# A change to a kernel

A Trainium2 kernel in raw Bass. Each change is traced through the code before it is run; then its result is given, and at the end why.

## The inputs

The reference program's inputs, by name, type and shape:

~~~text
x: float32 [2, 512, 512]
ctx_1024: float32 [2, 8192, 512]
mask_SxS2_bk0: bool [512, 8192]
L0_xattn_Wq: float32 [512, 512]
L0_xattn_bq: float32 [512]
L0_xattn_Wk: float32 [512, 512]
L0_xattn_bk: float32 [512]
L0_xattn_Wv: float32 [512, 512]
L0_xattn_bv: float32 [512]
L0_attn_W_dq: float32 [512, 128]
L0_attn_W_uq: float32 [128, 512]
L0_attn_W_dkv: float32 [512, 128]
L0_attn_W_uk: float32 [128, 512]
L0_attn_W_uv: float32 [128, 512]
L0_attn_W_o: float32 [512, 512]
L0_ffn_sim_matrix: float32 [512, 16]
L0_ffn_gates: float32 [16]
L0_ffn_q_proj: float32 [16, 512, 128]
L0_ffn_k_proj: float32 [16, 512, 128]
L0_ffn_v_proj: float32 [16, 512, 128]
L0_ffn_o_proj: float32 [16, 128, 512]
~~~

## The kernel

This version passes the check below. Parts that the changes do not touch are left out, as marked.

~~~python
from contextlib import ExitStack
import concourse.bass as bass
from concourse import mybir
F32 = mybir.dt.float32
F32R = mybir.dt.float32r
I32 = mybir.dt.int32
U8 = mybir.dt.uint8
ALU = mybir.AluOpType
ACT = mybir.ActivationFunctionType
AX = mybir.AxisListType
P = 128
B, S, D = 2, 512, 512
KEYS = 8192
NT = B * S // P
QT = S // P
DC = D // P
KB = 512
NB = KEYS // KB
# ... lines 19 to 21 left out
E, H = 16, 128
EPS = 1e-5
BIG = 1e30
LOWEST = -3e38
XSCALE = float(D) ** -0.5
class Mem:
    def __init__(self, nc, ctx, used=None):
        self.nc, self.ctx, self.used = nc, ctx, used
    def sb(self, name, shape, dt=F32):
        return self.ctx.enter_context(self.nc.sbuf_tensor(name, shape, dt))
    def sem(self, name):
        if self.used is None:
            return self.ctx.enter_context(self.nc.semaphore(name))
        self.used.append(self.nc.alloc_semaphore(name=name))
        return self.used[-1]
# ... lines 37 to 50 left out
def cross_attention(nc, T, io):
    with ExitStack() as ctx:
        m = Mem(nc, ctx, T["front_sems"])
        ps, x, ident, acc = T["ps"], T["x"], T["ident"], T["acc"]
# ... lines 55 to 71 left out
        bias = m.sb("mask_bias", [P, QT, KB])
# ... lines 73 to 75 left out
        rmax = m.sb("rmax", [P, NT])
        shift, corr, rsum = (m.sb(n, [P, NT, NB + 1]) for n in ("shift", "corr", "rsum"))
# ... lines 78 to 94 left out
        pool_step, dve_step = m.sem("a_pool_step"), m.sem("a_dve_step")
# ... lines 96 to 105 left out
        turned = [m.sem(f"ctx_turned{s}") for s in range(B)]
        split = [m.sem(f"ctx_split{s}") for s in range(B)]
# ... lines 108 to 111 left out
        p_ready, corr_ready = m.sem("p_ready"), m.sem("corr_ready")
        pt_ready, pthi_ready, ptlo_ready = m.sem("pt_ready"), m.sem("pt_hi_ready"), m.sem("pt_lo_ready")
        pv_ready, acc_done, l_step = m.sem("pv_ready"), m.sem("acc_done"), m.sem("l_step")
        SCORE, PT, PV, TURN = 0, 2, 4, 6
# ... lines 116 to 134 left out
        def tile(t):
            return slice(t * P, (t + 1) * P)
        with nc.Block() as block:
            @block.sync
            def _(sp):
                for s in range(B):
                    sp.sem_inc(ctx_in[s], 16)
                sp.sem_inc(mblk_in, 16)
                for i, n in enumerate(("bq", "bk")):
                    sp.dma_start(brow[i * DC:(i + 1) * DC], io[n].rearrange("(c p) -> c p", p=P)).then_inc(b_in, 16)
                xs = io["x"].rearrange("b (t p) d -> b p t d", p=P)
                for i, n in enumerate(("Wq", "Wk")):
                    sp.dma_start(wraw[:, i], io[n].rearrange("(c p) e -> p c e", p=P)).then_inc(w_in[i], 16)
                for b in range(B):
                    sp.dma_start(x[:, b * QT:(b + 1) * QT], xs[b]).then_inc(x_in[b], 16)
                for t in range(QT):
                    sp.dma_start(mask_rows[t], io["mask"].rearrange("(t p) k -> t p k", p=P)[t]).then_inc(mask_in[t], 16)
                sp.dma_start(T["latent"][:, 0:DC], io["Wv"].rearrange("(c p) e -> p c e", p=P)).then_inc(wv_in, 16)
                sp.dma_start(bv[:], io["bv"].rearrange("(a d) -> a d", a=1).to_broadcast([P, D])).then_inc(bv_in, 16)
                context = io["ctx"].rearrange("s (b k p) d -> s b p k d", k=KC, p=P)
                masks = io["mask"].rearrange("(t p) (b k) -> b p t k", p=P, k=KB)
                def load(r):
                    b = sp.value_load(live[0:1, bass.ds(r, 1)], min_val=0, max_val=NB - 1)
                    first = isinstance(r, int) and r == 0
                    for s in range(B):
                        if not first:
                            sp.wait_ge(turned[s], r * DC + DC)
                            apart(sp, T["waited"])
                            sp.wait_ge(split[s], r * 2 + 2)
                            apart(sp, T["waited"])
                        sp.dma_start(raw[:, s], context[s, b]).then_inc(ctx_in[s], 16)
                        if s == 0:
                            if not first:
                                sp.wait_ge(bias_ready, r * QT)
                                apart(sp, T["waited"])
                            sp.dma_start(mask[:], masks[b]).then_inc(mblk_in, 16)
                count = blocks(sp)
                load(0)
                load(1)
                sp.wait_ge(wv_split, 1 + DC)
                for i, n in enumerate(("dq", "dkv")):
                    sp.dma_start(T["dqkv"][:, i], io[n].rearrange("(c p) e -> p c e", p=P)).then_inc(T["weights_in"], 16)
                for n in ("uq", "uk", "uv"):
                    sp.dma_start(T[n][:], io[n]).then_inc(T["weights_in"], 16)
                taken(sp, count, load)
                for done in (*ctx_in, mblk_in):
                    sp.wait_ge(done, count * 16 + 32)
                    apart(sp, T["waited"])
            @block.gpsimd
            def _(pool):
# ... lines 185 to 225 left out
                def step(r):
                    first = isinstance(r, int)
# ... lines 228 to 252 left out
            def _(pe):
# ... lines 254 to 296 left out
                def query(i):
                    half, j = divmod(i, DC)
# ... lines 299 to 381 left out
                def step(r):
                    first = isinstance(r, int)
# ... lines 384 to 416 left out
            def _(act):
# ... lines 418 to 434 left out
                def query_hi(i):
                    half, j = divmod(i, DC)
                    act.wait_ge(g_ready, i + 1)
                    act.activation(ghi[:, j, half * 512:half * 512 + 512], ps[:, GB + i % 2], ACT.Identity,
                                   bias=wgcol[:, j:j + 1], scale=1.0).then_inc(g_hi, 1)
# ... lines 440 to 464 left out
                def probs(r, u):
                    act.wait_ge(shift_ready, r * NT + u + 1)
                    act.activation(p[:, u % 2], p[:, u % 2], ACT.Exp, bias=shift[:, u, bass.ds(r, 1)], scale=1.0,
                                   accum_out=rsum[:, u, bass.ds(r, 1)]).then_inc(p_ready, 1)
                    act.activation(corr[:, u, bass.ds(r, 1)], shift[:, u, bass.ds(r - 1, 1)], ACT.Exp,
                                   bias=shift[:, u, bass.ds(r, 1)], scale=-1.0).then_inc(corr_ready, 1)
# ... lines 471 to 474 left out
                def step(r):
                    first = isinstance(r, int)
# ... lines 477 to 494 left out
            def _(dve):
# ... lines 496 to 549 left out
                def query_lo(i):
                    half, j = divmod(i, DC)
# ... lines 552 to 622 left out
                def row_max(r, u):
# ... lines 624 to 628 left out
                    dve.tensor_tensor_reduce(out=p[:, u % 2], in0=ps[:, SCORE + u % 2], in1=bias[:, u % QT],
                                             scale=1.0, scalar=LOWEST, op0=ALU.add, op1=ALU.max,
                                             accum_out=rmax[:, u:u + 1]).then_inc(score_read, 1)
# ... lines 632 to 638 left out
                def accumulate(r, u):
# ... lines 640 to 643 left out
                    dve.scalar_tensor_tensor(out=acc[:, u % NT], in0=acc[:, u % NT], scalar=corr[:, u % NT, bass.ds(back, 1)],
                                             in1=ps[:, PV + u % 2], op0=ALU.mult, op1=ALU.add).then_inc(acc_done, 1)
                def constants():
                    dve.wait_ge(c_turned, 1)
                    step_(dve.tensor_reduce(c[:], ps[:, PV + 1, 0:2 * NT].rearrange("p (t a) -> p t a", a=2), AX.X, ALU.add))
                    dve.tensor_scalar(c[:], c[:], bb[:, 0:1], XSCALE, ALU.add, ALU.mult).then_inc(c_read, 1)
                def step(r):
                    first = isinstance(r, int)
                    for u in range(NT):
# ... lines 653 to 655 left out
                        if first and u == 1:
                            constants()
                        if u >= 1 or not first:
                            probs_lo(r, u - 1)
                        if u >= 2 or not first:
# ... lines 661 to 666 left out
                dve.wait_ge(state_set, 3)
                taken(dve, count, step)
                probs_lo(count + 1, -1)
                accumulate(count + 1, -2)
# ... lines 671 to 677 stand in the diff
    UNITS = [(b, g) for b in range(B) for g in range(3)]
    PARTS = (((0, 0, 0),), ((1, 512, 0),), ((3, 896, 0), (2, 1024, P)))
    SPAN = ((0, 512), (512, 384), (896, 384))
    COLUMN = {kt: at for part in PARTS for kt, at, _ in part}
    NU = len(UNITS)
    RING, XRING = 3, 3
    LOADS = 3 * 16
    NS = NH // 2 * B
    Q3 = 3 * H
# ... lines 687 to 692 left out
    GROUPS = [(which, c, half) for c in range(DC) for half in range(2) for which in range(2)]
# ... lines 694 to 699 left out
    with ExitStack() as ctx:
        m = Mem(nc, ctx)
        ps, x, ident, acc = T["ps"], T["x"], T["ident"], T["acc"]
        seen, lsum, linv, scale = (m.sb(n, [P, NT]) for n in ("seen", "lsum", "linv", "scale"))
# ... lines 704 to 716 left out
        with ExitStack() as in_heads:
            g = Mem(nc, in_heads)
            tri, closed_r, ident_r = g.sb("tri", [P, S]), g.sb("closed", [P, P], F32R), g.sb("ident_twice", [P, 2, P], F32R)
            rmax, sums_all, inv_all = g.sb("head_max", [P, 2, NT]), g.sb("head_sums", [P, P]), g.sb("head_sums_inv", [P, P])
# ... lines 721 to 723 left out
        qkT = m.sb("head_qkT", [P, 4, DC, B * S], F32R)
        oThi, oTlo = qkT[:, 0], qkT[:, 1]
        xnhi, xnlo = qkT[:, 2], qkT[:, 3]
        with ExitStack() as in_heads:
# ... lines 728 to 737 left out
            pT = [g.sb(f"head_probsT{i}", [P, B, 1280])[:] for i in range(RING - 1)]
            mrow = [[g.sb(f"max_row_{h}{j}", [NT, P], F32R) for h in ("hi", "lo")] for j in range(2)]
        T["ohi"], T["olo"] = m.sb("O_hi", [P, E, D], F32R), m.sb("O_lo", [P, E, D], F32R)
# ... lines 741 to 751 left out
        dve_step, pool_step = m.sem("c_dve_step"), m.sem("c_pool_step")
        a_turned, a_hi, a_lo, v_ready, x_ready = (m.sem(n) for n in ("a_turned", "a_hi", "a_lo", "wv_ready", "x1_ready"))
# ... lines 754 to 765 left out
        unit_ready, p_ready = m.sem("unit_ready"), m.sem("hp_ready")
        pv_ready, o_copied, l_copied, o_split = m.sem("hpv_ready"), m.sem("ho_copied"), m.sem("hl_copied"), m.sem("o_split")
# ... lines 768 to 775 left out
        turned, hi_ready, lo_ready = m.sem("xn3_turned"), m.sem("xn3_hi"), m.sem("xn3_lo")
# ... lines 777 to 780 left out
        raw_in = [m.sem(f"expert_in{j}") for j in range(2)]
        split = [m.sem(f"expert_split{j}") for j in range(2)]
        y_ready, y_added = m.sem("y_ready"), m.sem("y_added")
        A_TURN, AV, X_TURN, LAT = 0, 2, 4, 6
# ... lines 785 to 790 stand in the diff
            return slice(t * P, (t + 1) * P)
        def rows_(a):
            return a.unsqueeze(2).to_broadcast([P, NT, E])
        def cols_(a):
            return a.unsqueeze(1).to_broadcast([P, NT, E])
        with nc.Block() as block:
            @block.sync
            def _(sp):
                def load(h):
                    c, j = divmod(h, HC)
                    sp.wait_ge(qk_lo, (c + 1) * PER)
                    if h >= HC:
                        sp.wait_ge(unit_ready, (h - HC + 1) * NU)
                    at = slice(j * DK, (j + 1) * DK)
                    for i, src in enumerate((qkT[at, 0:4:2, c], qkT[at, 0:4:3, c], qkT[at, 1:3, c])):
                        sp.dma_start(qk3[j][i * DK:(i + 1) * DK].bitcast(F32), src.bitcast(F32)).then_inc(qk_in[j], 16)
                for j in range(2):
                    sp.sem_inc(split[j], 4)
                sp.dma_start(sim[:], io["sim"].rearrange("(c p) e -> p c e", p=P)).then_inc(g_in, 16)
                sp.dma_start(gates[:], io["gates"].rearrange("(a e) -> a e", a=1).to_broadcast([P, E])).then_inc(g_in, 16)
                sp.wait_ge(a_turned, NT)
                sp.dma_start(wraw, io["Wo"].rearrange("(c p) e -> p c e", p=P)).then_inc(wo_in, 16)
                def spread(c):
                    sp.wait_ge(inv_ready, c + 1)
                    if c >= 1:
                        sp.wait_ge(o_split, B * c)
                    at = slice(c * HC * NT, (c + 1) * HC * NT)
                    sp.dma_start(inv_rows[at], inv_all[at]).then_inc(inv_out, 16)
                    sp.wait_ge(inv_out, 16 * (c + 1))
                    for j in range(HC):
                        h = c * HC + j
                        row = inv_rows[h * NT:(h + 1) * NT].rearrange("(a t) r -> a (t r)", a=1)
                        sp.dma_start(oT[j * DK:(j + 1) * DK, SPREAD_IN[c]], row.to_broadcast([DK, B * S])).then_inc(spread_in, 16)
                for h in range(NH):
                    load(h)
                    if h in (10, 14):
                        spread((h - 10) // 4)
                spread(2)
                sp.wait_ge(pv_ready, NS)
                qkv = [io[n].rearrange("e (c p) h -> e p c h", p=P) for n in ("qp", "kp", "vp")]
                with sp.Fori(1, E // 2 + 1) as r:
                    for j in range(2):
                        e = r * 2 + (j - 2)
                        sp.wait_ge(split[j], r * 4)
                        apart(sp, T["waited"])
                        for n in range(3):
                            sp.dma_start(raw[j][:, :, n], qkv[n][e]).then_inc(raw_in[j], 16)
# ... lines 838 to 843 stand in the diff
                def max_rows(h):
                    j = h % HC
                    pool.wait_ge(max_lo, h + 1)
# ... lines 847 to 850 left out
                for n, n_ in enumerate(("uq", "uk", "uv")):
                    pool.tensor_copy(lhi_w[n], T[n_]).then_inc(w_split, 1)
                    pool.wait_ge(w_split, 2 * n + 1)
                    pool.tensor_tensor(llo_w[n], T[n_], lhi_w[n].bitcast(F32), ALU.subtract).then_inc(w_split, 1)
                pool.memset(eps[:], EPS).then_inc(eps_set, 1)
                link(pool.memset(tri[:], 0.0))
                pool.affine_select(out=tri[:, S - P:S], in_=tri[:, S - P:S], compare_op=ALU.is_ge, fill=-BIG, base=0,
                                   pattern=[[-1, P]], channel_multiplier=1).then_inc(tri_set, 1)
                pool.wait_ge(tri_set, 1)
                pool.tensor_copy(closed_r[:], tri[:, S - P:S]).then_inc(tri_set, 1)
                pool.tensor_copy(ident_r[:], ident[:].unsqueeze(1).to_broadcast([P, 2, P])).then_inc(tri_set, 1)
                pool.iota(rev_i[:], pattern=[[-1, E]], base=E, channel_multiplier=0).then_inc(rev_set, 1)
# ... lines 863 to 865 left out
                pool.tensor_tensor(simsq[:], sim[:], sim[:], ALU.mult).then_inc(simsq_ready, 1)
                pool.tensor_copy(simh[:, :, 0], sim[:]).then_inc(sim_split, 1)
                pool.wait_ge(sim_split, 1)
                pool.tensor_tensor(simh[:, :, 1], sim[:], simh[:, :, 0].bitcast(F32), ALU.subtract).then_inc(sim_split, 1)
# ... lines 870 to 874 left out
                def sums(s):
                    pair, b = divmod(s, B)
# ... lines 877 to 882 left out
                def normalise(c, b):
# ... lines 884 to 887 left out
                    pool.tensor_tensor(oTlo[:, c, side(b)], oT[:, c, side(b)], oThi[:, c, side(b)].bitcast(F32),
                                       ALU.subtract).then_inc(o_split, 1)
# ... lines 890 to 899 left out
                with pool.Fori(1, E // 2 + 1) as r:
                    for j in range(2):
# ... lines 902 to 905 left out
                        pool.wait_ge(y_added, r * U + (j * NT - NT))
                        apart(pool, T["waited"])
                        raw_j = raw[j][:].rearrange("p c n h -> p c (n h)")
                        pool.tensor_copy(whi[j], raw_j).then_inc(split[j], 1)
                        pool.wait_ge(split[j], r * 4 + 1)
                        pool.tensor_tensor(wlo[j], raw_j, whi[j].bitcast(F32), ALU.subtract).then_inc(split[j], 1)
                        pool.tensor_copy(T["ohi"][:, bass.ds(e, 1)], oraw[:].unsqueeze(1)).then_inc(split[j], 1)
# ... lines 913 to 918 stand in the diff
                def turn_acc(t):
                    if t >= 2:
                        pe.wait_ge(a_lo, t - 1)
                    for d in range(DC):
                        ins = pe.transpose(ps[:, A_TURN + t % 2, d * P:(d + 1) * P], acc[:, t, d * P:(d + 1) * P], ident[:])
                    ins.then_inc(a_turned, 1)
                def attended(t):
                    pe.wait_ge(a_lo, t + 1)
                    if t >= 2:
                        pe.wait_ge(x_ready, t - 1)
# ... lines 929 to 942 left out
                def latent(i):
                    half, which = divmod(i, 2)
                    pe.wait_ge(x_copied, (half + 1) * QT)
# ... lines 946 to 952 left out
                def group(n):
                    which, c, half = GROUPS[n]
# ... lines 955 to 984 left out
                def unit(h, u):
                    j, (b, g) = h % HC, UNITS[u]
                    if u == 0:
                        pe.wait_ge(max_in[j], (h // HC + 1) * 32)
                    n = h * NU + u
                    if n >= 3:
                        pe.wait_ge(p_ready, n - 2)
                    for kt, _, col in PARTS[g]:
                        wide, k0 = S - kt * P, b * S + kt * P
                        pe.matmul(ps[:, UNIT + g, col:col + wide], qk3[j][:, 1, k0:k0 + P], qk3[j][:, 0, k0:k0 + wide],
                                  start=col == 0, stop=False, skip_group_check=True)
                    n = len(PARTS[g])
                    pe.matmul(ps[:, UNIT + g, 0:n * P], closed_r[:], ident_r[:, 0:n].rearrange("p n q -> p (n q)"), start=False,
                              stop=True, skip_group_check=True).then_inc(unit_ready, 1)
# ... lines 999 to 1045 left out
                for k in range(NH + 2):
                    def rows(*ts):
# ... lines 1048 to 1104 left out
                def expert(r, n):
                    j, t = divmod(n, NT)
                    if t == 0:
                        pe.wait_ge(split[j], r * 4 + 2)
                    pe.wait_ge(y_added, r * U + (n + 1 - NT))
                    i = 0
                    for d in range(DC):
                        for a, b in ((xnhi, whi), (xnlo, whi), (xnhi, wlo)):
                            ins = pe.matmul(ps[:, YBANK[t], 0:Q3], a[:, d, tile(t)], b[j][:, d], start=i == 0,
                                            stop=i == 3 * DC - 1)
                            i += 1
                    ins.then_inc(y_ready, 1)
# ... lines 1117 to 1143 left out
                expert(1, 1)
# ... lines 1145 to 1147 left out
                expert(1, 2)
# ... lines 1149 to 1152 left out
                expert(1, 3)
# ... lines 1154 to 1160 left out
                pe.wait_ge(lo_ready, NT)
                expert(1, 4)
                expert(1, 5)
                expert(1, 6)
# ... lines 1165 to 1173 stand in the diff
                    act.wait_ge(a_turned, t + 1)
                    if t >= 2:
                        act.wait_ge(v_ready, t - 1)
                    act.copy(aThi[:, t % 2], ps[:, A_TURN + t % 2].rearrange("p (c r) -> p c r", c=DC)).then_inc(a_hi, 1)
                def columns(t):
                    act.wait_ge(x_turned, t + 1)
                    act.copy(xnT[:, :, t * P:(t + 1) * P], ps[:, X_TURN + t % 2].rearrange("p (c r) -> p c r", c=DC)).then_inc(x_copied, 1)
                def latent_hi(i):
                    half, which = divmod(i, 2)
                    act.wait_ge(l_ready, i + 1)
                    act.copy(lhi[:, which, side(half)], ps[:, LAT + i % 2]).then_inc(lhi_ready, 1)
                def group_hi(n):
                    which, c, half = GROUPS[n]
                    act.wait_ge(qk_ready, n + 1)
                    act.copy(qkT[:, 2 * which, c, side(half)], ps[:, GBANK[n]]).then_inc(qk_hi, 1)
                def val_copy(t):
                    act.wait_ge(val_ready, t + 1)
                    act.copy(v[:, t], ps[:, LAT + t % 2]).then_inc(val_copied, 1)
                def max_high(h):
# ... lines 1193 to 1195 left out
                    act.activation(mrow[h % 2][0][:], ps[0:NT, TURN, 0:P], ACT.Copy, scale=-1.0).then_inc(max_hi, 1)
                def probs(h, u):
                    b, g = UNITS[u]
                    at, n = SPAN[g]
                    act.wait_ge(unit_ready, h * NU + u + 1)
# ... lines 1201 to 1203 left out
                def outputs(s):
                    pair, b = divmod(s, B)
# ... lines 1206 to 1210 left out
                def late_high(s):
                    pair, b = divmod(s, B)
# ... lines 1213 to 1215 left out
                def sums(s):
                    pair = s // B
# ... lines 1218 to 1276 left out
                act.copy(colsq[:], ps[:, COLSQ, 0:E]).then_inc(colsq_copied, 1)
# ... lines 1278 to 1287 left out
                act.wait_ge(colsq_copied, 2)
                act.activation(norm_e, colsq[:], ACT.Sqrt).then_inc(norm_ready, 1)
                act.wait_ge(sq_ready, NT)
                act.activation(norm_n, rowsq, ACT.Sqrt).then_inc(norm_ready, 1)
# ... lines 1292 to 1297 stand in the diff
                link(dve.tensor_scalar(seen[:], T["m_run"][:], -0.5 * BIG, None, ALU.is_gt))
                link(dve.tensor_tensor(lsum[:], T["l_run"][:], seen[:], ALU.mult))
                link(dve.reciprocal(linv[:], lsum[:]))
                link(dve.tensor_tensor(scale[:], linv[:], seen[:], ALU.mult))
                def acc_lo(t):
                    dve.wait_ge(a_hi, t + 1)
                    dve.tensor_tensor(aTlo[:, t % 2], ps[:, A_TURN + t % 2].rearrange("p (c r) -> p c r", c=DC),
                                      aThi[:, t % 2].bitcast(F32), ALU.subtract).then_inc(a_lo, 1)
                def add(t):
                    dve.wait_ge(v_ready, t + 1)
                    dve.scalar_tensor_tensor(out=x[:, t], in0=ps[:, AV + t % 2], scalar=scale[:, t:t + 1], in1=x[:, t],
                                             op0=ALU.mult, op1=ALU.add).then_inc(x_ready, 1)
                    dve.wait_ge(x_ready, t + 1)
                    link(dve.bn_stats(stats[:, t, :], x[:, t, :]))
                    link(dve.bn_aggr(mv[:, t, :], stats[:, t, :]))
                    dve.tensor_scalar(varp[:, t:t + 1], mv[:, t, 1:2], EPS, None, ALU.add).then_inc(var_ready, 1)
                def normed(t):
                    dve.wait_ge(std_ready, t + 1)
                    link(dve.reciprocal(rstd[:, t:t + 1], std[:, t:t + 1]))
                    if t >= XRING:
                        dve.wait_ge(x_turned, t - XRING + 1)
                    dve.tensor_scalar(xn[:, t % XRING], x[:, t], mv[:, t, 0:1], rstd[:, t:t + 1], ALU.subtract,
                                      ALU.mult).then_inc(xn_ready, 1)
                def latent_lo(i):
                    half, which = divmod(i, 2)
# ... lines 1323 to 1325 left out
                def group_lo(n):
                    which, c, half = GROUPS[n]
# ... lines 1328 to 1330 left out
                def row_max(h, t):
# ... lines 1332 to 1335 left out
                    dve.tensor_tensor_reduce(out=ps[:, ROW + t % 2, 0:n], in0=ps[:, ROW + t % 2, 0:n], in1=tri[:, S - n:S],
                                             scale=1.0, scalar=LOWEST, op0=ALU.add, op1=ALU.max,
                                             accum_out=rmax[:, h % 2, t:t + 1]).then_inc(row_read, 1)
# ... lines 1339 to 1372 left out
                def late(s):
                    pair, b = divmod(s, B)
# ... lines 1375 to 1436 left out
                link(dve.tensor_tensor(sel1, sel1, rows_(idle), ALU.mult))
# ... lines 1438 to 1440 left out
                link(dve.tensor_scalar(on, on, BIG, -BIG, ALU.mult, ALU.add))
                link(dve.tensor_tensor(g_on, g_on, on, ALU.add))
                link(dve.tensor_reduce(gmax, g_on, AX.X, ALU.max))
                dve.tensor_tensor(key, g_on, rows_(gmax), ALU.subtract).then_inc(x_asked, 1)
                dve.wait_ge(x_exp, 1)
                link(dve.tensor_reduce(gsum, ex, AX.X, ALU.add))
                link(dve.reciprocal(ginv, gsum))
                link(dve.tensor_tensor(w[:], ex, rows_(ginv), ALU.mult))
                def add_expert(r, n):
                    j, t = divmod(n, NT)
                    dve.wait_ge(y_added, r * U + (n + 1 - NT))
                    dve.wait_ge(y_ready, r * U + (n + 1))
                    dve.scalar_tensor_tensor(out=y[:, t], in0=ps[:, YBANK[t], 0:Q3], scalar=w[:, t, bass.ds(r * 2 + (j - 2), 1)],
                                             in1=y[:, t], op0=ALU.mult, op1=ALU.add).then_inc(y_added, 1)
                for t in range(NT):
                    dve.wait_ge(y_ready, U + t + 1)
# ... lines 1457 to 1654 stand in the diff
        T = {"ps": ctx.enter_context(nc.psum_tensor("ps", [P, 8, 512], F32))}
        T["x"] = m.sb("x", [P, NT, D])
        T["ident"] = m.sb("ident", [P, P])
        T["ones"] = m.sb("ones", [P, P])
# ... lines 1659 to 1663 left out
        T["w"], T["y"] = m.sb("w", [P, NT, E]), T["acc"][:, :, 0:3 * H]
        with ExitStack() as late:
            m = Mem(nc, late)
            T["m_run"], T["l_run"] = m.sb("m_run", [P, NT]), m.sb("l_run", [P, NT])
            with ExitStack() as until_experts:
                T["latent"] = Mem(nc, until_experts).sb("latent_weights", [P, 5, D])
            with ExitStack() as until_experts:
                T["latent_lo"] = Mem(nc, until_experts).sb("latent_weights_lo", [P, 5, D], F32R)
            T["raw1"], T["oraw"] = m.sb("expert_raw1", [P, DC, 3, H]), m.sb("expert_out_raw", [P, D])
            T["gate_words"] = m.sb("gate_words", [P, D])
            T["dqkv"] = T["latent"][:, 0:2].rearrange("p i (c e) -> p i c e", e=DCQ)
            T["uq"], T["uk"], T["uv"] = (T["latent"][:, 2 + i] for i in range(3))
# ... lines 1676 to 1683 stand in the diff
        "sim": "L0_ffn_sim_matrix", "gates": "L0_ffn_gates", "qp": "L0_ffn_q_proj", "kp": "L0_ffn_k_proj",
        "vp": "L0_ffn_v_proj", "op": "L0_ffn_o_proj"}
def kernel(**inputs):
    import numpy as _np
# ... lines 1688 to 1691 left out
    arrays, io = {}, {}
    for name, key in _INS.items():
# ... lines 1694 to 1696 left out
        io[name] = nc.dram_tensor(f"in_{name}_dram", a.shape, dt, kind="ExternalInput").ap()
    out = nc.dram_tensor("out_dram", (B, S, D), _mybir.dt.from_np(_np.dtype("float32")), kind="ExternalOutput").ap()
    program(nc, io, out)
    r = _run(nc, [arrays], core_ids=[0])
    return r.results[0]["out_dram"]
~~~

## The check

Each version is built for the chip and then run in the instruction-level simulator with its race detector on. The run must end, and the outputs must be finite and agree with the reference within bounds. A version can fail by a data race, a semaphore race, a deadlock, NaN or inf, wrong values, a read of memory that it has not written, or a refusal by the build. The simulator fills memory that was never written with NaN and refuses most reads of bytes that still belong to an earlier tile.

## Change 1, to the kernel above

~~~diff
--- before.py
+++ after.py
@@ -671,7 +671,188 @@
                 accumulate(count + 1, -1)
                 dve.wait_ge(shift_ready, count * NT + NT)
                 dve.tensor_tensor(m_run[:].unsqueeze(2), c[:].unsqueeze(2), shift[:, :, bass.ds(count, 1)], ALU.subtract)
-def attention_and_experts(nc, T, io):
+def expert_attention(m, T, y_added, out):
+    SC = float(H) ** -0.5
+    ASIDE = 4
+    NA = E // ASIDE
+    ROUNDS = NT + 3
+    ps, x, ident, w, y = T["ps"], T["x"], T["ident"], T["w"], T["y"]
+    qkT, p, pT, rmax, nb, rsum, rinv, o, ohi, olo, aside, aside_sum = T["attention"]
+    dve_step = m.sem("g_dve_step")
+    qk_turned, qk_copied = m.sem("qk_turned"), m.sem("qk_copied")
+    s_ready, r_ready, nb_ready, p_ready = m.sem("ys_ready"), m.sem("yr_ready"), m.sem("ynb_ready"), m.sem("yp_ready")
+    pt_ready, pt_copied, pv_ready, o_ready = m.sem("ypt_ready"), m.sem("ypt_copied"), m.sem("ypv_ready"), m.sem("yo_ready")
+    o_turned, o_hi, o_lo = m.sem("yo_turned"), m.sem("yo_hi"), m.sem("yo_lo")
+    unit_ready, added, set_aside, aside_added = (m.sem(n) for n in ("o_unit_ready", "unit_added", "set_aside", "aside_added"))
+    x_ready, stored = m.sem("x3_ready"), m.sem("stored")
+    SCORE, TURN, PT, PV, UNIT = 0, 2, 3, 4, 5
+    QK = ((5, 4), (5, 6))
+    ALL = (E + 2) * NT
+    BESIDE = (("tile", 4), ("qk", 0), ("tile", 5), (0, 0), ("tile", 6), (1, 0), (1, 1), ("tile", 7), (2, 1), (2, 2), ("qk", 1),
+              (2, 0), (3, 2), (3, 3), (3, 0), (3, 1), (4, 2), (4, 0), (4, 1), (4, 3))
+    UNITS = [(2 * pair + i, e) for pair in range(NT // 2) for e in range(E) for i in range(2)]
+    by_act = [e % ASIDE == 1 for t, e in UNITS]
+    acts = [sum(by_act[:n + 1]) for n in range(len(UNITS))]
+    dves = [n + 1 - a for n, a in enumerate(acts)]
+    def schedule(tile, turned, round_, unit):
+        for what, n in BESIDE:
+            if what == "tile":
+                tile(n)
+            elif what == "qk":
+                turned(n)
+            else:
+                round_(what, n)
+        rest = [(i, part) for i in range(5, ROUNDS) for part in range(4)]
+        for n in range(len(UNITS)):
+            unit(n)
+            if n % 4 == 2 and rest:
+                round_(*rest.pop(0))
+    def sync(sp):
+        rows = out.rearrange("b (t p) d -> (b t) p d", p=P)
+        for t in range(NT):
+            sp.wait_ge(x_ready, t + 1)
+            sp.dma_start(rows[t], x[:, t]).then_inc(stored, 16)
+        sp.wait_ge(stored, 16 * NT)
+    def tensor(pe, tile):
+        def turn_qk(b):
+            for which in range(2):
+                pe.wait_ge(y_added, ALL - NT + (b + 1) * QT)
+                for k in range(QT):
+                    ins = pe.transpose(ps[:, QK[b][which], k * P:(k + 1) * P], y[:, b * QT + k, which * H:(which + 1) * H], ident[:])
+                ins.then_inc(qk_turned, 1)
+        def round_(i, part):
+            if part == 0 and i < NT:
+                b = i // QT
+                if i % QT == 0:
+                    pe.wait_ge(qk_copied, 2 * b + 2)
+                if i >= 2:
+                    pe.wait_ge(p_ready, i - 1)
+                if i == 1:
+                    pe.wait_ge(y_added, ALL - NT + 5)
+                pe.matmul(ps[:, SCORE + i % 2], qkT[:, 0, i * P:(i + 1) * P], qkT[:, 1, b * S:(b + 1) * S],
+                          start=True, stop=True).then_inc(s_ready, 1)
+            if part == 1 and 1 <= i <= NT:
+                u = i - 1
+                pe.wait_ge(p_ready, u + 1)
+                if u >= 1:
+                    pe.wait_ge(pt_copied, u)
+                for k in range(QT):
+                    ins = pe.transpose(ps[:, PT, k * P:(k + 1) * P], p[:, u % 2, k * P:(k + 1) * P], ident[:])
+                ins.then_inc(pt_ready, 1)
+            if part == 2 and 2 <= i <= NT + 1:
+                u = i - 2
+                pe.wait_ge(pt_copied, u + 1)
+                if u >= 1:
+                    pe.wait_ge(o_ready, u)
+                for k in range(QT):
+                    ins = pe.matmul(ps[:, PV, 0:H], pT[:, u % 2, k * P:(k + 1) * P],
+                                    y[:, (u // QT) * QT + k, 2 * H:3 * H], start=k == 0, stop=k == QT - 1)
+                ins.then_inc(pv_ready, 1)
+            if part == 3 and i >= 3:
+                u = i - 3
+                pe.wait_ge(o_ready, u + 1)
+                if u >= 1:
+                    pe.wait_ge(o_lo, u)
+                pe.transpose(ps[:, TURN, 0:P], o[:, u], ident[:]).then_inc(o_turned, 1)
+        def unit(n):
+            t, e = UNITS[n]
+            if e == 0:
+                pe.wait_ge(o_lo, t + 1)
+                pe.wait_ge(qk_copied, 2 * B)
+            if n >= 3:
+                if by_act[n - 3]:
+                    pe.wait_ge(set_aside, acts[n - 3])
+                else:
+                    pe.wait_ge(added, dves[n - 3])
+            for i, (a, b) in enumerate(((ohi, T["ohi"]), (olo, T["ohi"]), (ohi, T["olo"]))):
+                ins = pe.matmul(ps[:, UNIT + n % 3], a[:, t], b[:, e], start=i == 0, stop=i == 2)
+            ins.then_inc(unit_ready, 1)
+        schedule(tile, turn_qk, round_, unit)
+    def scalar(act):
+        def copy_qk(b):
+            for which in range(2):
+                act.wait_ge(qk_turned, 2 * b + which + 1)
+                act.copy(qkT[:, which, b * S:(b + 1) * S], ps[:, QK[b][which]]).then_inc(qk_copied, 1)
+        def round_(i, part):
+            if part == 0 and i < NT:
+                act.wait_ge(nb_ready, i + 1)
+                if i >= 2:
+                    act.wait_ge(pt_ready, i - 1)
+                act.activation(p[:, i % 2], ps[:, SCORE + i % 2], ACT.Exp, bias=nb[:, i:i + 1], scale=SC,
+                               accum_out=rsum[:, i:i + 1]).then_inc(p_ready, 1)
+            if part == 1 and 1 <= i <= NT:
+                u = i - 1
+                act.wait_ge(pt_ready, u + 1)
+                if u >= 2:
+                    act.wait_ge(pv_ready, u - 1)
+                act.copy(pT[:, u % 2], ps[:, PT]).then_inc(pt_copied, 1)
+            if part == 3 and i >= 3:
+                u = i - 3
+                act.wait_ge(o_turned, u + 1)
+                act.copy(ohi[:, u], ps[:, TURN, 0:P]).then_inc(o_hi, 1)
+        def unit(n):
+            t, e = UNITS[n]
+            if by_act[n]:
+                act.wait_ge(unit_ready, n + 1)
+                if t >= 2 and e == 1:
+                    act.wait_ge(aside_added, (t - 1) * (NA - 1))
+                act.activation(aside[:, t % 2, e // ASIDE], ps[:, UNIT + n % 3], ACT.Copy,
+                               scale=w[:, t, e:e + 1]).then_inc(set_aside, 1)
+        schedule(lambda t: None, copy_qk, round_, unit)
+    def gpsimd(pool):
+        def unit(n):
+            t, e = UNITS[n]
+            if by_act[n] and e >= ASIDE:
+                k, i = e // ASIDE, t % 2
+                pool.wait_ge(set_aside, acts[n])
+                if k == 1:
+                    if t >= 2:
+                        pool.wait_ge(x_ready, t - 1)
+                    pool.tensor_tensor(aside_sum[:, i], aside[:, i, 0], aside[:, i, 1], ALU.add).then_inc(aside_added, 1)
+                else:
+                    pool.wait_ge(aside_added, (t - i) * (NA - 1) + 2 * (k - 2) + i + 1)
+                    pool.tensor_tensor(aside_sum[:, i], aside_sum[:, i], aside[:, i, k], ALU.add).then_inc(aside_added, 1)
+        schedule(lambda t: None, lambda b: None, lambda i, part: None, unit)
+    def vector(dve, tile):
+        last_add = {}
+        def round_(i, part):
+            if part == 0 and i < NT:
+                dve.wait_ge(s_ready, i + 1)
+                dve.tensor_reduce(rmax[:, i:i + 1], ps[:, SCORE + i % 2], AX.X, ALU.max).then_inc(dve_step, 1)
+                dve.wait_ge(dve_step, i + 1)
+                dve.tensor_scalar(nb[:, i:i + 1], rmax[:, i:i + 1], -SC, None, ALU.mult).then_inc(nb_ready, 1)
+            if part == 2 and 2 <= i <= NT + 1:
+                u = i - 2
+                dve.wait_ge(p_ready, u + 1)
+                dve.reciprocal(rinv[:, u:u + 1], rsum[:, u:u + 1]).then_inc(r_ready, 1)
+                dve.wait_ge(r_ready, u + 1)
+                dve.wait_ge(pv_ready, u + 1)
+                dve.tensor_scalar(o[:, u], ps[:, PV, 0:H], rinv[:, u:u + 1], None, ALU.mult).then_inc(o_ready, 1)
+            if part == 3 and i >= 3:
+                u = i - 3
+                dve.wait_ge(o_hi, u + 1)
+                dve.tensor_tensor(olo[:, u], ps[:, TURN, 0:P], ohi[:, u].bitcast(F32), ALU.subtract).then_inc(o_lo, 1)
+        def other_experts(t):
+            dve.wait_ge(added, last_add[t])
+            dve.wait_ge(aside_added, (t - t % 2) * (NA - 1) + 2 * (NA - 2) + t % 2 + 1)
+            dve.tensor_tensor(x[:, t], x[:, t], aside_sum[:, t % 2], ALU.add).then_inc(x_ready, 1)
+        def unit(n):
+            t, e = UNITS[n]
+            if not by_act[n]:
+                dve.wait_ge(unit_ready, n + 1)
+                if e > 0:
+                    dve.wait_ge(added, last_add[t])
+                dve.scalar_tensor_tensor(out=x[:, t], in0=ps[:, UNIT + n % 3], scalar=w[:, t, e:e + 1], in1=x[:, t],
+                                         op0=ALU.mult, op1=ALU.add).then_inc(added, 1)
+                last_add[t] = dves[n]
+            if e == 3 and t % 2 and t >= 3:
+                other_experts(t - 3)
+                other_experts(t - 2)
+        schedule(tile, lambda b: None, round_, unit)
+        other_experts(NT - 2)
+        other_experts(NT - 1)
+    return sync, tensor, scalar, gpsimd, vector
+def attention_and_experts(nc, T, io, out):
     HC = P // DK
     SC = float(DK) ** -0.5
     AHEAD = 2
@@ -785,6 +966,8 @@
         ROW, UNIT, TURN, PV = 0, 2, 5, 6
         X3_TURN, LOGITS, COLSQ = 6, 2, 5
         halves = ((0, 0), (1, 0), (0, 1))
+        attend = expert_attention(m, T, y_added, out)
+        attend_sync, attend_tensor, attend_scalar, attend_gpsimd, attend_vector = attend
         def side(half):
             return slice(half * S, half * S + S)
         def tile(t):
@@ -838,6 +1021,7 @@
                         sp.wait_ge(split[1 - j], r * 4 + 4 * j)
                         apart(sp, T["waited"])
                         sp.dma_start(oraw[:], io["op"][e]).then_inc(raw_in[j], 16)
+                attend_sync(sp)
             @block.gpsimd
             def _(pool):
                 link = chained(pool, pool_step)
@@ -913,6 +1097,7 @@
                         pool.wait_ge(split[j], r * 4 + 3)
                         pool.tensor_tensor(T["olo"][:, bass.ds(e, 1)], oraw[:].unsqueeze(1),
                                            T["ohi"][:, bass.ds(e, 1)].bitcast(F32), ALU.subtract).then_inc(split[j], 1)
+                attend_gpsimd(pool)
             @block.tensor
             def _(pe):
                 pe.sem_inc(y_ready, U)
@@ -1165,9 +1350,12 @@
                 pe.wait_ge(logits_read, 1)
                 for n in range(7, U):
                     expert(1, n)
-                with pe.Fori(2, E // 2 + 1) as r:
+                with pe.Fori(2, E // 2) as r:
                     for n in range(U):
                         expert(r, n)
+                for n in range(NT + QT):
+                    expert(E // 2, n)
+                attend_tensor(pe, lambda t: expert(E // 2, NT + t))
             @block.scalar
             def _(act):
                 def acc_hi(t):
@@ -1292,6 +1480,7 @@
                 act.activation(primed[:, 1:2], varp[:, NT - 1:NT], ACT.Exp, scale=-1.0).then_inc(colsq_copied, 1)
                 act.wait_ge(x_asked, 1)
                 act.activation(ex, key, ACT.Exp).then_inc(x_exp, 1)
+                attend_scalar(act)
             @block.vector
             def _(dve):
                 link = chained(dve, dve_step)
@@ -1457,198 +1646,18 @@
                     dve.tensor_scalar(y[:, t], ps[:, YBANK[t], 0:Q3], w[:, t, 0:1], None, ALU.mult).then_inc(y_added, 1)
                 for n in range(NT, U):
                     add_expert(1, n)
-                with dve.Fori(2, E // 2 + 1) as r:
+                with dve.Fori(2, E // 2) as r:
                     for n in range(U):
                         add_expert(r, n)
+                for n in range(NT + QT):
+                    add_expert(E // 2, n)
+                attend_vector(dve, lambda t: add_expert(E // 2, NT + t))
 def attention_memory(m, T):
     NA = E // 4
     T["attention"] = (m.sb("qkT", [P, 2, B * S]), m.sb("y_probs", [P, 2, S]), m.sb("y_probsT", [P, 2, S]),
                       *(m.sb("y_" + n, [P, NT]) for n in ("max", "nb", "sum", "inv")), m.sb("y_out", [P, NT, H]),
                       m.sb("y_outT_hi", [P, NT, P], F32R), m.sb("y_outT_lo", [P, NT, P], F32R),
                       m.sb("aside", [P, 2, NA, D]), m.sb("aside_sum", [P, 2, D]))
-def expert_attention(nc, T, io, out):
-    SC = float(H) ** -0.5
-    ASIDE = 4
-    NA = E // ASIDE
-    ROUNDS = NT + 3
-    with ExitStack() as ctx:
-        m = Mem(nc, ctx)
-        ps, x, ident, w, y = T["ps"], T["x"], T["ident"], T["w"], T["y"]
-        qkT, p, pT, rmax, nb, rsum, rinv, o, ohi, olo, aside, aside_sum = T["attention"]
-        dve_step = m.sem("g_dve_step")
-        qk_turned, qk_copied = m.sem("qk_turned"), m.sem("qk_copied")
-        s_ready, r_ready, nb_ready, p_ready = m.sem("ys_ready"), m.sem("yr_ready"), m.sem("ynb_ready"), m.sem("yp_ready")
-        pt_ready, pt_copied, pv_ready, o_ready = m.sem("ypt_ready"), m.sem("ypt_copied"), m.sem("ypv_ready"), m.sem("yo_ready")
-        o_turned, o_hi, o_lo = m.sem("yo_turned"), m.sem("yo_hi"), m.sem("yo_lo")
-        unit_ready, added, set_aside, aside_added = (m.sem(n) for n in ("unit_ready", "unit_added", "set_aside", "aside_added"))
-        x_ready, stored = m.sem("x3_ready"), m.sem("stored")
-        SCORE, TURN, PT, PV, UNIT = 0, 2, 3, 4, 5
-        UNITS = [(2 * pair + i, e) for pair in range(NT // 2) for e in range(E) for i in range(2)]
-        by_act = [e % ASIDE == 1 for t, e in UNITS]
-        acts = [sum(by_act[:n + 1]) for n in range(len(UNITS))]
-        dves = [n + 1 - a for n, a in enumerate(acts)]
-        def schedule(round_, unit):
-            parts = [(i, part) for i in range(ROUNDS) for part in range(4)]
-            first, rest = parts[:5 * 4], parts[5 * 4:]
-            for i, part in first:
-                round_(i, part)
-            for n in range(len(UNITS)):
-                unit(n)
-                if n % 4 == 2 and rest:
-                    round_(*rest.pop(0))
-        with nc.Block() as block:
-            @block.sync
-            def _(sp):
-                rows = out.rearrange("b (t p) d -> (b t) p d", p=P)
-                for t in range(NT):
-                    sp.wait_ge(x_ready, t + 1)
-                    sp.dma_start(rows[t], x[:, t]).then_inc(stored, 16)
-                sp.wait_ge(stored, 16 * NT)
-            @block.tensor
-            def _(pe):
-                def turn_qk(b):
-                    for which in range(2):
-                        if b == 1:
-                            pe.wait_ge(qk_copied, which + 1)
-                        for k in range(QT):
-                            ins = pe.transpose(ps[:, UNIT + which, k * P:(k + 1) * P], y[:, b * QT + k, which * H:(which + 1) * H], ident[:])
-                        ins.then_inc(qk_turned, 1)
-                def round_(i, part):
-                    if part == 0 and i < NT:
-                        b = i // QT
-                        if i in (0, 2):
-                            turn_qk(i // 2)
-                        if i % QT == 0:
-                            pe.wait_ge(qk_copied, 2 * b + 2)
-                        if i >= 2:
-                            pe.wait_ge(p_ready, i - 1)
-                        pe.matmul(ps[:, SCORE + i % 2], qkT[:, 0, i * P:(i + 1) * P], qkT[:, 1, b * S:(b + 1) * S],
-                                  start=True, stop=True).then_inc(s_ready, 1)
-                    if part == 1 and 1 <= i <= NT:
-                        u = i - 1
-                        pe.wait_ge(p_ready, u + 1)
-                        if u >= 1:
-                            pe.wait_ge(pt_copied, u)
-                        for k in range(QT):
-                            ins = pe.transpose(ps[:, PT, k * P:(k + 1) * P], p[:, u % 2, k * P:(k + 1) * P], ident[:])
-                        ins.then_inc(pt_ready, 1)
-                    if part == 2 and 2 <= i <= NT + 1:
-                        u = i - 2
-                        pe.wait_ge(pt_copied, u + 1)
-                        if u >= 1:
-                            pe.wait_ge(o_ready, u)
-                        for k in range(QT):
-                            ins = pe.matmul(ps[:, PV, 0:H], pT[:, u % 2, k * P:(k + 1) * P],
-                                            y[:, (u // QT) * QT + k, 2 * H:3 * H], start=k == 0, stop=k == QT - 1)
-                        ins.then_inc(pv_ready, 1)
-                    if part == 3 and i >= 3:
-                        u = i - 3
-                        pe.wait_ge(o_ready, u + 1)
-                        if u >= 1:
-                            pe.wait_ge(o_lo, u)
-                        pe.transpose(ps[:, TURN, 0:P], o[:, u], ident[:]).then_inc(o_turned, 1)
-                def unit(n):
-                    t, e = UNITS[n]
-                    if e == 0:
-                        pe.wait_ge(o_lo, t + 1)
-                        pe.wait_ge(qk_copied, 2 * B)
-                    if n >= 3:
-                        if by_act[n - 3]:
-                            pe.wait_ge(set_aside, acts[n - 3])
-                        else:
-                            pe.wait_ge(added, dves[n - 3])
-                    for i, (a, b) in enumerate(((ohi, T["ohi"]), (olo, T["ohi"]), (ohi, T["olo"]))):
-                        ins = pe.matmul(ps[:, UNIT + n % 3], a[:, t], b[:, e], start=i == 0, stop=i == 2)
-                    ins.then_inc(unit_ready, 1)
-                schedule(round_, unit)
-            @block.scalar
-            def _(act):
-                def copy_qk(b):
-                    for which in range(2):
-                        act.wait_ge(qk_turned, 2 * b + which + 1)
-                        act.copy(qkT[:, which, b * S:(b + 1) * S], ps[:, UNIT + which]).then_inc(qk_copied, 1)
-                def round_(i, part):
-                    if part == 0 and i < NT:
-                        if i in (0, 2):
-                            copy_qk(i // 2)
-                        act.wait_ge(nb_ready, i + 1)
-                        if i >= 2:
-                            act.wait_ge(pt_ready, i - 1)
-                        act.activation(p[:, i % 2], ps[:, SCORE + i % 2], ACT.Exp, bias=nb[:, i:i + 1], scale=SC,
-                                       accum_out=rsum[:, i:i + 1]).then_inc(p_ready, 1)
-                    if part == 1 and 1 <= i <= NT:
-                        u = i - 1
-                        act.wait_ge(pt_ready, u + 1)
-                        if u >= 2:
-                            act.wait_ge(pv_ready, u - 1)
-                        act.copy(pT[:, u % 2], ps[:, PT]).then_inc(pt_copied, 1)
-                    if part == 3 and i >= 3:
-                        u = i - 3
-                        act.wait_ge(o_turned, u + 1)
-                        act.copy(ohi[:, u], ps[:, TURN, 0:P]).then_inc(o_hi, 1)
-                def unit(n):
-                    t, e = UNITS[n]
-                    if by_act[n]:
-                        act.wait_ge(unit_ready, n + 1)
-                        if t >= 2 and e == 1:
-                            act.wait_ge(aside_added, (t - 1) * (NA - 1))
-                        act.activation(aside[:, t % 2, e // ASIDE], ps[:, UNIT + n % 3], ACT.Copy,
-                                       scale=w[:, t, e:e + 1]).then_inc(set_aside, 1)
-                schedule(round_, unit)
-            @block.gpsimd
-            def _(pool):
-                def unit(n):
-                    t, e = UNITS[n]
-                    if by_act[n] and e >= ASIDE:
-                        k, i = e // ASIDE, t % 2
-                        pool.wait_ge(set_aside, acts[n])
-                        if k == 1:
-                            if t >= 2:
-                                pool.wait_ge(x_ready, t - 1)
-                            pool.tensor_tensor(aside_sum[:, i], aside[:, i, 0], aside[:, i, 1], ALU.add).then_inc(aside_added, 1)
-                        else:
-                            pool.wait_ge(aside_added, (t - i) * (NA - 1) + 2 * (k - 2) + i + 1)
-                            pool.tensor_tensor(aside_sum[:, i], aside_sum[:, i], aside[:, i, k], ALU.add).then_inc(aside_added, 1)
-                schedule(lambda i, part: None, unit)
-            @block.vector
-            def _(dve):
-                last_add = {}
-                def round_(i, part):
-                    if part == 0 and i < NT:
-                        dve.wait_ge(s_ready, i + 1)
-                        dve.tensor_reduce(rmax[:, i:i + 1], ps[:, SCORE + i % 2], AX.X, ALU.max).then_inc(dve_step, 1)
-                        dve.wait_ge(dve_step, i + 1)
-                        dve.tensor_scalar(nb[:, i:i + 1], rmax[:, i:i + 1], -SC, None, ALU.mult).then_inc(nb_ready, 1)
-                    if part == 2 and 2 <= i <= NT + 1:
-                        u = i - 2
-                        dve.wait_ge(p_ready, u + 1)
-                        dve.reciprocal(rinv[:, u:u + 1], rsum[:, u:u + 1]).then_inc(r_ready, 1)
-                        dve.wait_ge(r_ready, u + 1)
-                        dve.wait_ge(pv_ready, u + 1)
-                        dve.tensor_scalar(o[:, u], ps[:, PV, 0:H], rinv[:, u:u + 1], None, ALU.mult).then_inc(o_ready, 1)
-                    if part == 3 and i >= 3:
-                        u = i - 3
-                        dve.wait_ge(o_hi, u + 1)
-                        dve.tensor_tensor(olo[:, u], ps[:, TURN, 0:P], ohi[:, u].bitcast(F32), ALU.subtract).then_inc(o_lo, 1)
-                def other_experts(t):
-                    dve.wait_ge(added, last_add[t])
-                    dve.wait_ge(aside_added, (t - t % 2) * (NA - 1) + 2 * (NA - 2) + t % 2 + 1)
-                    dve.tensor_tensor(x[:, t], x[:, t], aside_sum[:, t % 2], ALU.add).then_inc(x_ready, 1)
-                def unit(n):
-                    t, e = UNITS[n]
-                    if not by_act[n]:
-                        dve.wait_ge(unit_ready, n + 1)
-                        if e > 0:
-                            dve.wait_ge(added, last_add[t])
-                        dve.scalar_tensor_tensor(out=x[:, t], in0=ps[:, UNIT + n % 3], scalar=w[:, t, e:e + 1], in1=x[:, t],
-                                                 op0=ALU.mult, op1=ALU.add).then_inc(added, 1)
-                        last_add[t] = dves[n]
-                    if e == 3 and t % 2 and t >= 3:
-                        other_experts(t - 3)
-                        other_experts(t - 2)
-                schedule(round_, unit)
-                other_experts(NT - 2)
-                other_experts(NT - 1)
 def program(nc, io, out):
     with ExitStack() as ctx:
         m = Mem(nc, ctx)
@@ -1676,8 +1685,7 @@
             T["front_sems"] = []
             cross_attention(nc, T, io)
             reusable_last(nc, T["front_sems"])
-            attention_and_experts(nc, T, io)
-            expert_attention(nc, T, io, out)
+            attention_and_experts(nc, T, io, out)
 _INS = {"x": "x", "ctx": "ctx_1024", "mask": "mask_SxS2_bk0", "Wq": "L0_xattn_Wq", "bq": "L0_xattn_bq",
         "Wk": "L0_xattn_Wk", "bk": "L0_xattn_bk", "Wv": "L0_xattn_Wv", "bv": "L0_xattn_bv", "dq": "L0_attn_W_dq",
         "uq": "L0_attn_W_uq", "dkv": "L0_attn_W_dkv", "uk": "L0_attn_W_uk", "uv": "L0_attn_W_uv", "Wo": "L0_attn_W_o",
~~~

### Trace

1. The hunks in diff order.
 - Hunk 1 moves `expert_attention` ahead of `attention_and_experts` and turns it into five closures. It renames one semaphore to `o_unit_ready`, adds `QK = ((5, 4), (5, 6))`, `ALL` and `BESIDE`, and adds `y_added` waits in `turn_qk` and `round_`.
 - Hunk 2 calls it inside `attention_and_experts`, with that function's `m`. About twenty-two semaphores become live beside the earlier ones.
 - Hunks 3 and 4 append `attend_sync(sp)` and `attend_gpsimd(pool)` after the expert loops.
 - Hunk 5 shortens PE's loop to `Fori(2, E // 2)`, then runs `expert(E // 2, n)` for n 0 to 11 and `attend_tensor`. Hunk 6 appends `attend_scalar(act)`. Hunk 7 treats DVE as hunk 5 treats PE.
 - Hunk 8 deletes the old function and its own `nc.Block()`. The last hunk changes the call.

2. Loop counts. `Fori(2, E // 2)` gives r = 2 to 7, since the old end `E // 2 + 1` had to give 8. Rows n = 0 to 11 at r = 8 follow, and `tile(4)` to `tile(7)` give n = 12 to 15. All 16 rows of r = 8 run on both PE and DVE. The weight index is `bass.ds(8 * 2 + (j - 2), 1)`, so 14 or 15, inside E = 16. Closed.

3. Value of `y_added`. U must be 16 (two experts of eight tiles). At r = 1, n = 8, the wait is for 16 + 1 = 17, so the counter begins at 8 above the first expert's eight increments or equivalently reaches 24 after them. That reading needs correction in the next step.

4. Correction: row n waits r * U + (n + 1 - NT), which is the state with the same tile's previous add done. For n = 8, tile 0 of expert 0 done is 17, so the base is 16. After 16 experts of 8 tiles it is 16 + 128 = 144, and `ALL = 18 * 8 = 144`. `turn_qk(0)` waits for 136 + 4 = 140, so tiles 0 to 3 of the last expert are added. `turn_qk(1)` waits for 144. Above that base only DVE `add_expert` and the first-expert writes raise it, in queue order. The y reads are therefore ordered.

5. Can `BESIDE` deadlock? PE: tile 4, qk 0 (140), tile 5, (0,0) on `qk_copied` 2, tile 6, (1,0) on `y_added` 141, then (1,1) on `p_ready` 1. DVE: tile 4, tile 5, (0,0), tile 6, (1,0), tile 7. ACT: copies, (0,0), (1,0), (1,1). `p_ready` 1 needs `nb_ready` 1, which DVE gives before tile 6. At (2,2), PE needs `pt_copied` 1 and DVE needs `pv_ready` 1, both earlier. qk 1 needs 144, reached by DVE tile 7, whose `y_ready` PE has already issued. At (3,2) PE needs `pt_copied` 2 and `o_ready` 1. At (4,0) it needs `qk_copied` 4, and ACT runs qk 1 before (2,0). The remaining rounds start at 5, so every part up to round 4 appears once. No cycle.

6. PSUM banks. `QK[0]` writes banks 5 and 4. `QK[1]` reuses bank 5 after PE waited on `qk_copied` 2 at (0,0), and bank 6 after 144. `PV` in bank 4 at (2,2) also follows `qk_copied` 2. The `UNIT` banks 5 to 7 wait for `qk_copied` 4. Banks 0, 1, 3, 4 and 5 must be free of tiles not yet added; `YBANK` is left out, so this part cannot be decided. The extra wait at i = 1 for 141 fits a tile 4 in bank 1.

7. SBUF. The call of `attention_memory` and what it may share space with are left out. The semaphore total is likewise not computable, so no refusal can be derived from it. The rename to `o_unit_ready` removes the visible clash with `unit_ready`.

8. New ordering that the removed block gave. The old function opened a new block after the expert block ended, so every engine's work was behind it. Now PE continues directly. Which operands in `unit` come from another engine? `for i, (a, b) in enumerate(((ohi, T["ohi"]), (olo, T["ohi"]), (ohi, T["olo"])))` reads `b[:, e]` for e 0 to 15. Local `ohi` and `olo` come from ACT and DVE, ordered by `pe.wait_ge(o_lo, t + 1)`. `T["ohi"]` and `T["olo"]` are written by Pool.

9. Pool at r = 8, j = 1 (e = 15). `split[j]` starts at 4 from `sp.sem_inc(split[j], 4)` and gains 4 per trip, so it enters the trip at 32. `tensor_copy(whi[j], raw_j)` brings 33, `wlo` brings 34, `tensor_copy(T["ohi"][:, bass.ds(e, 1)], ...)` brings 35, and the `T["olo"]` subtraction brings 36. PE's wait is `pe.wait_ge(split[j], r * 4 + 2)`, which is 34. It covers `whi` and `wlo` only; the writes that bring 35 and 36 come after it.

10. Is there another route from those two Pool writes to PE's read at n = 30 (t = 0, e = 15)? Up to there PE waits in `unit` on `o_lo`, `qk_copied`, `set_aside` and `added`.
 - `o_lo` comes from DVE, through `o_hi` and `o_turned`; no Pool increment is in that chain.
 - `y_added` is DVE, which waits only on `y_ready` and itself.
 - `set_aside` is ACT. Its wait on Pool's `aside_added` stands under `if t >= 2 and e == 1`, so not for the first pair.
 - `added` is DVE, whose `aside_added` wait is in `other_experts`, first called at t = 3, e = 3.
 - SP does wait for `split`, but its later work only stores x and releases nobody.
 The first two units of e = 15 (n = 30 and 31) therefore read `T["ohi"][:, 15]` and `T["olo"][:, 15]` with nothing ordering them after Pool's writes.

11. Could queue position help? The Trainium skill's overview says engines are independent processors that synchronise only through semaphores. Pool's program order alone orders nothing on PE, and PE has observed Pool only up to 34. In time Pool probably finishes long before, since the last expert's matmuls and five rounds lie between, so the values would likely be right. A detector of unordered accesses still reports it.

12. Other moved reads. `w` on ACT follows DVE through `o_lo` and `unit_ready`. x is updated by DVE after its own earlier work, and SP stores behind `x_ready`. Pool's reads of `aside` wait on `set_aside`. The `aside` writes wait on `unit_ready`, behind all expert matmuls in PE order. These close.

13. Weighing: the schedule has no cycle and the counts for y agree. The Pool-to-PE hand-over of the last expert's output weights lost the block boundary and received no wait for `split[1]` at 36. That gap stands on every schedule and does not depend on a hidden line, since Pool's writes with their increments, the loops on PE and DVE, `expert` and the whole of `tensor` are printed. Bank placement through `YBANK` and the hidden memory overlay are only possible faults. The forecast is a data race on `T["ohi"]` / `T["olo"]` at expert 15, between Pool's writes and PE's unit matmuls.

Verdict before the run: it fails with a data race (chance of passing: 9 in 100).

### Result

The version failed with a data race.

~~~text
RaceCondition: Single-core race (core 0)
READ(O_hi) without proper synchronization with prior op WRITE(O_hi) which is Pool instruction #222, but this READ is only synchronized with Pool instructions through #221.
Prior Instruction I-2963 :  PL TensorCopy out=[dt.float32r@O_hi_set:R[Pool_tmp_2970][[8192, 128], [1, 512]]] in=[dt.float32@expert_out_raw_set:[[512, 128], [1, 512]]]  update:S[expert_split1]++1
Current Instruction I-5510 :  PE Matmult wait:S[set_aside]>=8 out=[dt.float32@ps_set+2560:[[4096, 128], [1, 512]]] in=[dt.float32r@O_hi_set+7680:[[8192, 128], [1, 512]], dt.float32r@y_outT_hi_set:[[1024, 128], [1, 128]]] start_tensor_calc=True stop_tensor_calc=False tile_size=(128, 128) tile_position=(0, 0) 
~~~

## Trying a fix

Steps 9 and 10 found this fault. The prior write is Pool #222, the TensorCopy from `expert_out_raw` that raises `expert_split1` to 35; PE is synchronized only through #221, the `wlo` write at 34. The current read is PE's I-5510, at offset 7680 = 15 * 512. PE needs `split[1]` at 36.

~~~diff
--- before.py
+++ after.py
@@ -1356,4 +1356,5 @@
                 for n in range(NT + QT):
                     expert(E // 2, n)
+                pe.wait_ge(split[1], E // 2 * 4 + 4)
                 attend_tensor(pe, lambda t: expert(E // 2, NT + t))
             @block.scalar
~~~

The semaphore starts at 4 and gains 4 in each of eight trips, so 36 is its last value and covers both `T["ohi"]` and `T["olo"]` for expert 15. Expert 14 precedes them in Pool order. After 34, Pool needs only its own 35, so no deadlock arises. The remaining risk is a second fault hidden behind this one, in `YBANK` or the left-out memory overlay; the run had already reached unit 30 or later in PE's order, which weighs against it. Chance of passing: 90 in 100.

The patched version passed the check.

The run confirms that a wait for 36 closes the race on both weight copies; the patched version was not run on a chip. The patch cures the fault but waits earlier than needed, before `tile(4)`, so PE's last four tiles and first rounds can no longer overlap Pool's two final writes. With `split` passed in, a wait before unit 30 would keep that.

## Why change 1 failed

The deciding rule is that PE may rely only on the Pool work that its waits cover, directly or through another engine that has itself waited for that work. The Trainium skill's architecture overview agrees: engines synchronise only through semaphores.

In the passing kernel `expert_attention` had its own `nc.Block()`, and the only protection visible there is that block boundary. The merge removed it.

On a chip the same pair is unordered, but much PE work lies between, so whether stale weights would be read is not run and unclear.

The trace in hindsight. The forecast was right. Steps 9 and 10 decided it.

False steps:
- Step 1, "about twenty-two semaphores": the moved function makes 20.
- Step 1, "Hunk 8 deletes the old function": hunk 7 deletes it, and hunk 8 changes the call.
- Step 3, "the counter begins at 8 above": the base is 16, as step 4 corrects.
- Step 5, "both earlier": `pv_ready` 1 is raised by PE in (2,2) itself; only `pt_copied` 1 comes from an earlier part.
- Step 5, "every part up to round 4 appears once": (0,1), (0,2), (0,3), (1,2), (1,3) and (2,3) are absent, all of them empty.
- Step 10, "its later work only stores x": after its last wait on a `split` semaphore, SP still loads `oraw` for expert 15 and raises `raw_in[1]`. The conclusion stands, because SP never waits for more than 32 on `split[1]`.

Steps 6 and 7 rested on left-out lines (`YBANK`, memory overlay, semaphore total). The patched version's pass settles those doubts for the build and simulator only.

To carry over. When two blocks are merged, list each buffer the second part reads from another engine and compare the highest semaphore value the reader has waited for, directly or through a chain of waits on other engines, with the value its last write produces. Here PE had seen 34, and the output weights needed 36.
